# A change to a kernel

A Trainium2 kernel in Tile for eight cores. Each change is traced through the code before it is run; then its result is given, and at the end why.

## The inputs

From the reference program:

~~~python
kernel_name = 'mk_audio_tower_d1_tok_audfeat2048_r4_64c16b'
~~~

The reference program's inputs, by name, type and shape, before any split over the cores:

~~~text
x: bfloat16 [64, 96, 512]
L0_attn_Wq: bfloat16 [2048, 512]
L0_attn_Wk: bfloat16 [512, 512]
L0_attn_Wv: bfloat16 [512, 512]
L0_attn_Wo: bfloat16 [512, 2048]
L0_attn_qn_w: bfloat16 [128]
L0_attn_kn_w: bfloat16 [128]
L0_ffn_w1: bfloat16 [1408, 512]
L0_ffn_w2: bfloat16 [1408, 512]
L0_ffn_w3: bfloat16 [512, 1408]
~~~

## The kernel

This version passes the check below. Lines that stand in the diff are not repeated here, as marked.

~~~python
import numpy as np
import concourse.tile as tile
from concourse import mybir
F32 = mybir.dt.float32
BF = mybir.dt.bfloat16
F16 = mybir.dt.float16
I32 = mybir.dt.int32
AF = mybir.ActivationFunctionType
OP = mybir.AluOpType
AX = mybir.AxisListType
GRP = [list(range(8))]
R8 = ("core_a", "core_b", "hbm")
def input_shard_spec():
    return {
        "x": (R8, None, None),
        "L0_attn_Wq": (R8, None),
        "L0_attn_Wk": (("core_a", "core_b"), "hbm"),
        "L0_attn_Wv": (R8, None),
        "L0_attn_Wo": (None, R8),
        "L0_ffn_w1": ("hbm", ("core_a", "core_b")),
# ... lines 21 to 43 stand in the diff
    ident_d = nc.inline_tensor(ident_np.astype(bf), name="identc")
    mk = np.zeros((32, 640), np.float32)
    for t in range(32):
        mk[t, t:128:32] = 1.0
        for r in range(16):
            mk[t, 128 + 32 * r + t + 1 : 128 + 32 * r + 32] = -3.0e38
    mask_d = nc.inline_tensor(mk.astype(bf), name="maskc")
    bo = np.zeros((128, 4), np.float32)
    for b in range(4):
        bo[32 * b : 32 * b + 32, b] = 1.0
    bo_d = nc.inline_tensor(bo.astype(bf), name="blkones")
    x = ins["x"]
    out = outs[0]
    from contextlib import ExitStack
    with ExitStack() as es:
        cp = es.enter_context(tc.sbuf_pool(name="cp", bufs=1))
        wk = es.enter_context(tc.sbuf_pool(name="wk", bufs=2))
        psS = es.enter_context(tc.psum_pool(name="psS", bufs=2))
        psG = es.enter_context(tc.psum_pool(name="psG", bufs=2))
        def bigps(name, dt=F32, n=512):
            return psS.tile([128, 2, n], dt, name=name, tag="S")
        def psA(shape, name, dt=F32):
            return psG.tile(shape, dt, name=name, tag="GA")
        def psB(shape, name, dt=F32):
            return psG.tile(shape, dt, name=name, tag="GB")
        PS = (psA, psB)
# ... lines 70 to 80 stand in the diff
        nc.vector.memset(onesf[:], 1.0)
        om = cp.tile([128, 128], BF, name="om")
        nc.vector.memset(om[:], 1.0 / 512)
        nhalf = cp.tile([128, 16], F32, name="nhalf")
        nc.vector.memset(nhalf[:], -0.5)
        vT = cp.tile([128, 4, 8, 33], BF, name="vT")
        nc.vector.memset(vT[:, :, :, 32:33], 1.0)
        pg = cp.tile([128, 4], F32, name="pg")
# ... lines 89 to 100 stand in the diff
            nc.sync.dma_start(out=xt[32 * i : 32 * i + 32, g], in_=x[b].rearrange("(w c) t -> c w t", w=3))
        for b in range(8):
            ldx(b)
        nc.scalar.dma_start(out=wqn[:], in_=ins["L0_attn_Wq"].rearrange("(a p) f -> p a f", p=128))
# ... lines 105 to 112 stand in the diff
        I = ident[:, 0, :]
# ... lines 114 to 131 stand in the diff
                shared_outs=[eA[:], eG[:], eO[:], eF[0][:], eF[1][:], e3[:], *[t[:] for r in ey for t in r]],
                sems=10,
            )
        )
        S = cc.sems
# ... lines 137 to 148 stand in the diff
            for d in range(4):
# ... lines 150 to 285 stand in the diff
            rc = wk.tile([128, 4, 1], F32, name="rcs", bufs=1)
            nc.vector.reciprocal(rc[:], po[:, :, 32:33])
            nc.vector.tensor_tensor(hT[g][:, :, 32 * i : 32 * i + 32], po[:, :, 0:32], rc[:].to_broadcast([128, 4, 32]), OP.mult)
        def layernorm(g, src, y):
            ps = PS[g]
            pm = ps([128, 128], "pm")
            for d in range(4):
                nc.tensor.matmul(pm[:], om[:], src[:, d, :], start=(d == 0), stop=(d == 3))
            xc = wk.tile([128, 4, 128], BF, name="xc")
# ... lines 295 to 316 stand in the diff
                        if hb < 4:
                            hd = 4 * hb + j
                            w = eA[:, hd // 2, d * 256 + (hd % 2) * 128 : d * 256 + (hd % 2) * 128 + 128]
# ... lines 320 to 394 stand in the diff
                ctx = wk.tile([128, 16, 4, 32], F16, name="ctx1", tag="pT")
            for b in range(4):
                pc = ps([128, 16, 32], "pc")
                sl = slice(32 * b, 32 * b + 32)
                for gg in range(4):
                    nc.tensor.matmul(pc[:, 4 * gg : 4 * gg + 4, :], v[sl, gg, :], pTa[sl, gg, :], start=True, stop=True)
                if b % 2 == 0:
# ... lines 402 to 418 stand in the diff
                p = bigps("pf")
                for w in range(2):
                    wv = eF[w][:].rearrange("p (d h) f -> p d (h f)", d=4)
# ... lines 422 to 473 stand in the diff
~~~

## The check

Each version is built for the chip and then run in the instruction-level simulator with its race detector on. The run must end, and the outputs must be finite and agree with the reference within bounds. A version can fail by a data race, a semaphore race, a deadlock, NaN or inf, wrong values, a read of memory that it has not written, or a refusal by the build. The simulator fills memory that was never written with NaN and refuses most reads of bytes that still belong to an earlier tile. Tile gives a tile its slot at its first write; tiles of one tag take their slots in the order in which the code first writes them, while other ready work may be reordered; a deadlock over slots is found when the kernel is built.

## Change 1, to the kernel above

~~~diff
--- before.py
+++ after.py
@@ -21,23 +21,19 @@
         "L0_ffn_w2": ("hbm", ("core_a", "core_b")),
         "L0_ffn_w3": (R8, None),
     }
-def _rope_mats():
+def _rope_tab():
     inv = 1.0 / 10000.0 ** (np.arange(0, 128, 2, dtype=np.float32) / 128)
-    m = np.zeros((128, 32, 128), np.float32)
-    i = np.arange(64)
-    for t in range(32):
-        f = (np.float32(t) * inv).astype(np.float32)
-        c, s = np.cos(f), np.sin(f)
-        m[i, t, i] = c
-        m[i + 64, t, i + 64] = c
-        m[i + 64, t, i] = -s
-        m[i, t, i + 64] = s
+    f = (np.arange(32, dtype=np.float32)[None, :] * inv[:, None]).astype(np.float32)
+    c, s = np.cos(f), np.sin(f)
+    m = np.zeros((128, 32, 2), np.float32)
+    m[0:64, :, 0], m[0:64, :, 1] = c, s
+    m[64:128, :, 0], m[64:128, :, 1] = -s, c
     return m
 def kernel(tc, ins, outs):
     import ml_dtypes
     nc = tc.nc
     bf = ml_dtypes.bfloat16
-    rope_d = nc.inline_tensor(_rope_mats().reshape(128, 4096).astype(np.float16), name="ropec")
+    rope_d = nc.inline_tensor(_rope_tab().reshape(128, 64).astype(np.float16), name="ropec")
     ident_np = np.zeros((128, 256), np.float32)
     ident_np[:, 0:128] = np.eye(128)
     ident_np[:, 128:256] = 2 * np.eye(128)
@@ -70,11 +66,13 @@
         wu = cp.tile([128, 1], F32, name="wu")
         nc.vector.memset(wu[:], 0.0)
         wu2 = cp.tile([128, 1], F32, name="wu2")
-        nc.scalar.activation(wu2[:], wu[:], AF.Exp)
         ident = cp.tile([128, 2, 128], BF, name="ident")
         mask = cp.tile([32, 640], BF, name="mask")
         bones = cp.tile([128, 4], BF, name="bones")
-        sx = wk.tile([128, 2, 2, 512], BF, name="sx", tag="rope", bufs=1)
+        rtab = cp.tile([128, 32, 2], F16, name="rtab")
+        rdiag = cp.tile([128, 64], F16, name="rdiag")
+        rope = cp.tile([128, 32, 2, 64], F16, name="rope")
+        ropev = rope[:].rearrange("p t a f -> p t (a f)")
         ones = cp.tile([128, 128], BF, name="ones")
         nc.vector.memset(ones[:], 1.0)
         onesf = cp.tile([128, 128], F32, name="onesf")
@@ -89,12 +87,11 @@
         nc.vector.memset(pg[:], 0.0)
         xt = cp.tile([128, 2, 3, 512], BF, name="xt")
         xq, xk, xv = xt[:, :, 0, :], xt[:, :, 1, :], xt[:, :, 2, :]
-        wqn = cp.tile([128, 2, 512], BF, name="wqn")
+        wqn = cp.tile([128, 2, 512], BF, name="wqn", tag="wq")
         wkn = cp.tile([128, 256], BF, name="wkn")
         wvn = cp.tile([64, 512], BF, name="wvn")
         w12n = cp.tile([88, 2, 8, 128], BF, name="w12n")
-        w3n = cp.tile([64, 1408], BF, name="w3n")
-        won = cp.tile([128, 4, 256], BF, name="won")
+        won = cp.tile([128, 4, 256], BF, name="won", tag="wo")
         nw = cp.tile([128, 2], BF, name="nw")
         def ldx(b):
             g, i = divmod(b, 4)
@@ -105,8 +102,10 @@
         nc.scalar.dma_start(out=ident[:], in_=ident_d[:, :].rearrange("p (a f) -> p a f", a=2))
         nc.scalar.dma_start(out=wkn[:], in_=ins["L0_attn_Wk"][:, :])
         nc.scalar.dma_start(out=wvn[:], in_=ins["L0_attn_Wv"][:, :])
+        nc.scalar.activation(wu2[:], wu[:], AF.Exp)
+        nc.sync.dma_start(out=bones[:], in_=bo_d[:, :])
         nc.sync.dma_start(out=won[:], in_=ins["L0_attn_Wo"].rearrange("(a p) f -> p a f", p=128))
-        nc.sync.dma_start(out=bones[:], in_=bo_d[:, :])
+        nc.sync.dma_start(out=rtab[:], in_=rope_d[:, :].rearrange("p (t a) -> p t a", a=2))
         nc.sync.dma_start(out=nw[:, 0:1], in_=ins["L0_attn_qn_w"].rearrange("(p o) -> p o", o=1))
         nc.sync.dma_start(out=nw[:, 1:2], in_=ins["L0_attn_kn_w"].rearrange("(p o) -> p o", o=1))
         nc.sync.dma_start(out=mask[:], in_=mask_d[:, :])
@@ -114,18 +113,19 @@
         I2 = ident[:, 1, :]
         Ih = cp.tile([128, 128], F16, name="Ih")
         nw1 = cp.tile([128, 2], F32, name="nw1")
-        mA = cp.tile([128, 1536], BF, name="mA")
+        mA = cp.tile([128, 1536], BF, name="mA", tag="mA")
         eA = cp.tile([128, 8, 1536], BF, name="eA")
         mG = cp.tile([128, 4], F32, name="mG")
         eG = cp.tile([128, 8, 4], F32, name="eG")
         mO = cp.tile([128, 2, 512], BF, name="mO")
         eO = cp.tile([128, 8, 2, 512], BF, name="eO")
-        mF = [cp.tile([128, 704], BF, name=f"mF{w}") for w in range(2)]
+        mF1 = cp.tile([128, 704], BF, name="mF1")
         eF = [cp.tile([128, 8, 704], BF, name=f"eF{w}") for w in range(2)]
-        m3 = cp.tile([128, 11, 64], BF, name="m3")
         e3 = cp.tile([128, 8, 11, 64], BF, name="e3")
         my = [[cp.tile([128, 256], BF, name=f"my{g}{h}") for h in range(2)] for g in range(2)]
         ey = [[cp.tile([128, 8, 256], BF, name=f"ey{g}{h}") for h in range(2)] for g in range(2)]
+        gam = cp.tile([128, 4], F32, name="gam")
+        thr = cp.tile([128, 2, 4], F32, name="thr")
         cc = es.enter_context(
             tc.collective(
                 replica_groups=GRP,
@@ -137,12 +137,25 @@
         def bcast(e, m, sem, pat):
             inc = cc.remote_dma_broadcast_einops(e[:], m[:], remote_sem=sem, repeat=pat)
             cc.wait_inc(sem, inc, acquire=[e[:]])
-        def qkv_prep():
+        SC = float(1.0 / np.sqrt(32.0))
+        hT = [cp.tile([128, 4, 128], BF, name=f"hT{g}") for g in range(2)]
+        y1 = [cp.tile([128, 4, 128], F16, name=f"y1{g}") for g in range(2)]
+        vv = [cp.tile([128, 4, 128], F16, name=f"v{g}") for g in range(2)]
+        uq = [cp.tile([128, 80, 32], BF, name="uqA"), None]
+        sq = [cp.tile([128, 80, 32], BF, name="sqA"), None]
+        h2 = [cp.tile([128, 4, 128], BF, name=f"h2{g}") for g in range(2)]
+        y2 = [cp.tile([128, 4, 128], F16, name=f"y2{g}") for g in range(2)]
+        def warm(n):
+            pw = psA([128, 512], "pw")
+            for _ in range(n):
+                nc.tensor.matmul(pw[:, 0:256], om[:], onesf[:].bitcast(BF), start=True, stop=True)
+        def q_prep():
             pt = psB([128, 4, 256], "ptq", BF)
             for d in range(4):
                 for a in range(2):
                     nc.tensor.transpose(pt[:, d, a * 128 : (a + 1) * 128], wqn[:, a, d * 128 : (d + 1) * 128], I)
             nc.vector.tensor_copy(mA[:, 0:1024], pt[:].rearrange("p d f -> p (d f)"))
+        def kv_prep():
             pt = psB([128, 512], "ptk", BF)
             for d in range(2):
                 nc.tensor.transpose(pt[:, d * 128 : (d + 1) * 128], wkn[:, d * 128 : (d + 1) * 128], I)
@@ -150,136 +163,102 @@
                 nc.tensor.transpose(pt[:, 256 + d * 64 : 256 + (d + 1) * 64], wvn[:, d * 128 : (d + 1) * 128], I[0:64, 0:64])
             nc.vector.tensor_copy(mA[:, 1024:1536], pt[:])
             bcast(eA, mA, S[0], "R p f -> S p R f")
-        def late_loads():
+            w3n = cp.tile([64, 1408], BF, name="w3n", tag="wq")
             nc.vector.memset(w12n[0:1, 0, 0, 0:1], 0.0)
             nc.vector.memset(w12n[0:1, 1, 0, 0:1], 0.0)
             nc.vector.memset(w3n[0:1, 0:1], 0.0)
             nc.sync.dma_start(out=w12n[:, 0], in_=ins["L0_ffn_w1"].rearrange("(a p) f -> p a f", p=88))
             nc.sync.dma_start(out=w12n[:, 1], in_=ins["L0_ffn_w2"].rearrange("(a p) f -> p a f", p=88))
             nc.sync.dma_start(out=w3n[:], in_=ins["L0_ffn_w3"][:, :])
-        def rope_load():
-            r = wk.tile([128, 32, 128], F16, name="rope", tag="rope", bufs=1)
-            nc.sync.dma_start(out=r[:], in_=rope_d[:, :].rearrange("p (a f) -> p a f", a=32))
-            return r
-        def gamma_sums():
-            for w in range(2):
-                ab = wk.tile([88, 1024], BF, name="ab", tag="qt", bufs=1)
-                nc.scalar.activation(ab[:], w12n[:, w].rearrange("p a f -> p (a f)"), AF.Abs, accum_out=pg[0:88, w : w + 1])
-            ab = wk.tile([64, 1408], BF, name="ab3", tag="qt", bufs=1)
-            nc.scalar.activation(ab[:], w3n[:], AF.Abs, accum_out=pg[0:64, 2:3])
-            pgt = psB([128, 4], "pgt")
-            nc.tensor.matmul(pgt[:], onesf[:], pg[:], start=True, stop=True)
-            nc.vector.tensor_copy(mG[:], pgt[:])
-            bcast(eG, mG, S[1], "R p f -> S p R f")
+            return w3n
+        def rope_build():
+            nc.vector.tensor_tensor(rdiag[:], ident[:, 0, 0:64], ident[:, 0, 64:128], OP.add)
+            for c in range(4):
+                sl = slice(8 * c, 8 * c + 8)
+                nc.gpsimd.tensor_tensor(
+                    rope[:, sl],
+                    rdiag[:].unsqueeze(1).unsqueeze(1).to_broadcast([128, 8, 2, 64]),
+                    rtab[:, sl].unsqueeze(3).to_broadcast([128, 8, 2, 64]),
+                    OP.mult,
+                )
         def wo_prep():
             pt = psB([128, 2, 512], "pto", BF)
             for i in range(2):
                 for a in range(4):
                     nc.tensor.transpose(pt[:, i, a * 128 : (a + 1) * 128], won[:, a, i * 128 : (i + 1) * 128], I)
             nc.vector.tensor_copy(mO[:], pt[:])
-            bcast(eO, mO, S[2], "R p d f -> S p R d f")
-        def ffn_prep():
-            gam = cp.tile([128, 4], F32, name="gam")
-            nc.vector.tensor_reduce(gam[:], eG[:].rearrange("p r f -> p f r"), AX.X, OP.add)
-            thr = cp.tile([128, 2, 4], F32, name="thr")
-            n = 1.0 / (1408 * 512)
-            nc.vector.tensor_scalar(thr[:, 0, :], gam[:], 0.5 * n, 0.5e-8, OP.mult, OP.add)
-            nc.vector.tensor_scalar(thr[:, 1, :], gam[:], -0.5 * n, -0.5e-8, OP.mult, OP.add)
-            for w in range(2):
-                t = wk.tile([88, 8, 128], BF, name="qt", tag="qt", bufs=1)
-                nc.vector.tensor_scalar(t[:], w12n[:, w], thr[0:88, 0, w : w + 1], None, OP.is_gt)
-                nc.vector.tensor_scalar(w12n[:, w], w12n[:, w], thr[0:88, 1, w : w + 1], None, OP.is_lt)
-                nc.vector.tensor_tensor(t[:], w12n[:, w], t[:], OP.subtract)
-                pt = bigps(f"ptw{w}", BF, 352)
-                ptv = pt[:].rearrange("p a f -> p (a f)")
-                for a in range(8):
-                    nc.tensor.transpose(ptv[:, a * 88 : (a + 1) * 88], t[:, a, :], I[0:88, 0:88])
-                nc.vector.tensor_copy(mF[w][:], ptv)
-                bcast(eF[w], mF[w], S[3 + w], "R p f -> S p R f")
-            q3 = wk.tile([64, 1408], BF, name="q3", tag="qt", bufs=1)
-            nc.vector.tensor_scalar(q3[:], w3n[:], thr[0:64, 0, 2:3], None, OP.is_gt)
-            nc.vector.tensor_scalar(w3n[:], w3n[:], thr[0:64, 1, 2:3], None, OP.is_lt)
-            nc.vector.tensor_tensor(q3[:], w3n[:], q3[:], OP.subtract)
-            pt = bigps("ptw3", BF, 352)
-            ptv = pt[:].rearrange("p a f -> p (a f)").rearrange("p (a f) -> p a f", f=64)
-            for a in range(11):
-                nc.tensor.transpose(ptv[:, a, :], q3[:, a * 128 : (a + 1) * 128], I[0:64, 0:64])
-            nc.vector.tensor_copy(m3[:], ptv)
-            bcast(e3, m3, S[5], "R p a f -> S p R a f")
         def vtrans(g):
             pt = psB([128, 4, 128], f"ptv{g}", BF)
             for sb in range(4):
                 nc.tensor.transpose(pt[:, sb, :], xv[:, g, sb * 128 : (sb + 1) * 128], I)
             nc.vector.tensor_copy(vT[:, :, 4 * g : 4 * g + 4, 0:32], pt[:].rearrange("p s (b c) -> p s b c", b=4))
-        SC = float(1.0 / np.sqrt(32.0))
-        hT = [cp.tile([128, 4, 128], BF, name=f"hT{g}") for g in range(2)]
-        y1 = [cp.tile([128, 4, 128], F16, name=f"y1{g}") for g in range(2)]
-        uq = [None, None]
-        sq = [None, None]
-        vv = [cp.tile([128, 4, 128], F16, name=f"v{g}") for g in range(2)]
-        uq[0] = cp.tile([128, 80, 32], BF, name="uqA")
-        sq[0] = cp.tile([128, 80, 32], BF, name="sqA")
+        mb = cp.tile([128, 4], BF, name="mb")
+        fl = cp.tile([1, 1], I32, name="fl")
         def bound():
+            pn = psA([128, 2, 2, 16], "pn")
             for g in range(2):
-                nc.gpsimd.tensor_tensor(sx[:, g], xt[:, g, 0:2, :], xt[:, g, 0:2, :], OP.mult)
-            pn = psA([128, 2, 2, 4, 4], "pn")
+                sx = wk.tile([128, 2, 512], BF, name="sx", tag="qt", bufs=2)
+                nc.vector.tensor_tensor(sx[:], xt[:, g, 0:2, :], xt[:, g, 0:2, :], OP.mult)
+                for w in range(2):
+                    for tb in range(4):
+                        nc.tensor.matmul(pn[:, g, w, 4 * tb : 4 * tb + 4], sx[:, w, tb * 128 : (tb + 1) * 128], bones[:], start=True, stop=True)
+                nc.vector.tensor_reduce(mb[:, 2 * g : 2 * g + 2], pn[:, g], AX.X, OP.max)
+                yield
+            pm = psA([1, 2, 2, 128], "pmb")
             for g in range(2):
                 for w in range(2):
-                    for tb in range(4):
-                        nc.tensor.matmul(pn[:, w, g, tb, :], sx[:, g, w, tb * 128 : (tb + 1) * 128], bones[:], start=True, stop=True)
-            mb = cp.tile([128, 2], BF, name="mb")
-            nc.vector.tensor_reduce(mb[:], pn[:].rearrange("p w g t b -> p w (g t b)"), AX.X, OP.max)
-            pm = psA([1, 2, 128], "pmb")
-            for w in range(2):
-                nc.tensor.matmul(pm[:, w, :], mb[:, w : w + 1], I, start=True, stop=True)
+                    nc.tensor.matmul(pm[:, w, g, :], mb[:, 2 * g + w : 2 * g + w + 1], I, start=True, stop=True)
             m2 = cp.tile([1, 2], F32, name="m2")
-            nc.vector.tensor_reduce(m2[:], pm[:], AX.X, OP.max)
+            nc.vector.tensor_reduce(m2[:], pm[:].rearrange("p w g f -> p w (g f)"), AX.X, OP.max)
             m3_ = cp.tile([1, 1], F32, name="m3_")
             nc.vector.tensor_tensor(m3_[:], m2[:, 0:1], m2[:, 1:2], OP.mult)
-            fl = cp.tile([1, 1], I32, name="fl")
             nc.vector.tensor_scalar(fl[:], m3_[:], 50000.0, None, OP.is_le)
-            return fl
-        def tok(pr):
+            yield
+        pTs, pos = {}, {}
+        def s_tile(n):
+            pr, sb = divmod(n, 4)
             g, i0 = divmod(2 * pr, 4)
-            pT = wk.tile([128, 4, 2, 512], BF, name="pT")
-            for sb in range(4):
-                p = bigps("s2")
-                for j in range(2):
-                    sl = slice(32 * (i0 + j), 32 * (i0 + j) + 32)
-                    nc.tensor.matmul(p[:, j, :], xk[sl, g, sb * 128 : (sb + 1) * 128], xq[sl, g, :], start=True, stop=True)
-                nc.scalar.activation(pT[:, sb], p[:], AF.Exp, scale=SC)
-            po = psB([128, 2, 4, 33], "po")
+            if sb == 0:
+                pTs[pr] = wk.tile([128, 4, 2, 512], BF, name="pT")
+            p = bigps("s2")
+            for j in range(2):
+                sl = slice(32 * (i0 + j), 32 * (i0 + j) + 32)
+                nc.tensor.matmul(p[:, j, :], xk[sl, g, sb * 128 : (sb + 1) * 128], xq[sl, g, :], start=True, stop=True)
+            nc.scalar.activation(pTs[pr][:, sb], p[:], AF.Exp, scale=SC)
+        def pv(n):
+            pr, sb = divmod(n, 4)
+            g, i0 = divmod(2 * pr, 4)
+            if sb == 0:
+                pos[pr] = psB([128, 2, 4, 33], "po")
+            po, pT = pos[pr], pTs[pr]
             for j in range(2):
                 for tb in range(4):
-                    for sb in range(4):
-                        nc.tensor.matmul(po[:, j, tb, :], pT[:, sb, j, tb * 128 : (tb + 1) * 128], vT[:, sb, 2 * pr + j, :], start=(sb == 0), stop=(sb == 3))
-            rc = wk.tile([128, 2, 4, 1], F32, name="rc")
-            nc.vector.reciprocal(rc[:], po[:, :, :, 32:33])
-            for j in range(2):
-                i = i0 + j
-                nc.vector.tensor_tensor(hT[g][:, :, 32 * i : 32 * i + 32], po[:, j, :, 0:32], rc[:, j].to_broadcast([128, 4, 32]), OP.mult)
+                    first = sb == 0 and j == 0 and tb == 0
+                    nc.tensor.matmul(po[:, j, tb, :], pT[:, sb, j, tb * 128 : (tb + 1) * 128], vT[:, sb, 2 * pr + j, :], start=first, stop=(sb == 3), skip_group_check=True)
+            if sb == 3:
+                rc = wk.tile([128, 2, 4, 1], F32, name="rc")
+                nc.vector.reciprocal(rc[:], po[:, :, :, 32:33])
+                for j in range(2):
+                    i = i0 + j
+                    nc.vector.tensor_tensor(hT[g][:, :, 32 * i : 32 * i + 32], po[:, j, :, 0:32], rc[:, j].to_broadcast([128, 4, 32]), OP.mult)
         def tok_slow(b):
             g, i = divmod(b, 4)
             qs, ks = xq[32 * i : 32 * i + 32, g, :], xk[32 * i : 32 * i + 32, g, :]
             mx = wk.tile([128, 4], F32, name="mx", bufs=1)
-            for h in range(2):
-                p = bigps("s1")
-                for j in range(2):
-                    tb = 2 * h + j
-                    nc.tensor.matmul(p[:, j, :], qs[:, tb * 128 : (tb + 1) * 128], ks, start=True, stop=True)
-                nc.vector.tensor_reduce(mx[:, 2 * h : 2 * h + 2], p[:], AX.X, OP.max, negate=True)
+            for tb in range(4):
+                p = psA([128, 512], "s1")
+                nc.tensor.matmul(p[:], qs[:, tb * 128 : (tb + 1) * 128], ks, start=True, stop=True)
+                nc.vector.tensor_reduce(mx[:, tb : tb + 1], p[:], AX.X, OP.max, negate=True)
             dg = wk.tile([128, 4, 128], BF, name="dg", bufs=1)
             for tb in range(4):
                 nc.vector.tensor_scalar(dg[:, tb, :], I, mx[:, tb : tb + 1], None, OP.mult)
-            pT = wk.tile([128, 4, 512], BF, name="pTs", tag="pT")
-            for h in range(2):
-                p = bigps("s2")
-                for j in range(2):
-                    sb = 2 * h + j
-                    nc.tensor.matmul(p[:, j, :], ks[:, sb * 128 : (sb + 1) * 128], qs, start=True, stop=False)
-                    nc.tensor.matmul(p[:, j, :], ones[:], dg[:].rearrange("p a f -> p (a f)"), start=False, stop=True)
-                nc.scalar.activation(pT[:, 2 * h : 2 * h + 2, :], p[:], AF.Exp, scale=SC)
-            po = psB([128, 4, 33], "po")
+            pT = wk.tile([128, 4, 512], BF, name="pTs", tag="ctx", bufs=1)
+            for sb in range(4):
+                p = psA([128, 512], "s3")
+                nc.tensor.matmul(p[:], ks[:, sb * 128 : (sb + 1) * 128], qs, start=True, stop=False)
+                nc.tensor.matmul(p[:], ones[:], dg[:].rearrange("p a f -> p (a f)"), start=False, stop=True)
+                nc.scalar.activation(pT[:, sb, :], p[:], AF.Exp, scale=SC)
+            po = psB([128, 4, 33], "pos")
             for tb in range(4):
                 for sb in range(4):
                     nc.tensor.matmul(po[:, tb, :], pT[:, sb, tb * 128 : (tb + 1) * 128], vT[:, sb, b, :], start=(sb == 0), stop=(sb == 3))
@@ -295,22 +274,56 @@
             nc.vector.tensor_tensor(xc[:], src[:], pm[:].unsqueeze(1).to_broadcast([128, 4, 128]), OP.subtract)
             s2 = wk.tile([128, 4, 128], BF, name="s2q")
             nc.vector.tensor_tensor(s2[:], xc[:], xc[:], OP.mult)
-            pv = ps([128, 1], "pv")
+            yield
+            pv_ = ps([128, 1], "pv")
             for d in range(4):
-                nc.tensor.matmul(pv[:], s2[:, d, :], om[:, 0:1], start=(d == 0), stop=(d == 3))
+                nc.tensor.matmul(pv_[:], s2[:, d, :], om[:, 0:1], start=(d == 0), stop=(d == 3))
             va = wk.tile([128, 1], F32, name="va")
-            nc.vector.tensor_scalar(va[:], pv[:], 1e-5, None, OP.add)
+            nc.vector.tensor_scalar(va[:], pv_[:], 1e-5, None, OP.add)
             rs = wk.tile([128, 1], F32, name="rs")
             nc.gpsimd.tensor_tensor(rs[:], va[:], nhalf[:, 0:1], OP.pow)
+            yield
             dg = wk.tile([128, 128], BF, name="dgl")
             nc.vector.tensor_scalar(dg[:], I, rs[:], None, OP.mult)
             pb = ps([128, 128], "pbl")
             nc.tensor.matmul(pb[:], ones[:], dg[:], start=True, stop=True)
             nc.vector.tensor_tensor(y[:], xc[:], pb[:].unsqueeze(1).to_broadcast([128, 4, 128]), OP.mult)
+            yield
+        krs, rqs = {}, {}
         def qkv(g):
             ps = PS[g]
             y = y1[g]
-            for hb in [4, 0, 1, 2, 3]:
+            if g == 1:
+                uq[1] = wk.tile([128, 80, 32], BF, name="uqB", tag="pT")
+                sq[1] = wk.tile([128, 80, 32], BF, name="sqB", tag="pT")
+            u, s2 = uq[g], sq[g]
+            st = {}
+            def kchain(n):
+                if n == 0:
+                    pss = bigps("pssk")
+                    for kg in range(4):
+                        nc.tensor.matmul(pss[:, 1, kg : kg + 1], s2[:, 64 + 4 * kg : 68 + 4 * kg, :], ones[:, 0:1], start=True, stop=True)
+                    for t in range(32):
+                        nc.tensor.matmul(pss[:, 0, t * 16 : t * 16 + 16], ropev[:, t, :], u[:, 64:80, t], start=True, stop=True)
+                    ss = wk.tile([128, 4], F32, name="ssk")
+                    nc.vector.tensor_scalar(ss[:], pss[:, 1, 0:4], 1.0 / 128, 1e-6, OP.mult, OP.add)
+                    rk = wk.tile([128, 4], F32, name="rk")
+                    nc.gpsimd.tensor_tensor(rk[:], ss[:], nhalf[:, 0:4], OP.pow)
+                    st["kr0"] = wk.tile([128, 16, 32], F16, name="kr0", bufs=1)
+                    nc.scalar.copy(st["kr0"][:], pss[:, 0, :].rearrange("p (t h) -> p h t", h=16))
+                    st["rk"] = rk
+                elif n == 1:
+                    dk = wk.tile([128, 4, 128], F16, name="dk", bufs=1)
+                    for kg in range(4):
+                        nc.vector.tensor_scalar(dk[:, kg, :], I, st["rk"][:, kg : kg + 1], None, OP.mult)
+                    st["dk"] = dk
+                else:
+                    prk = bigps("prk")
+                    nc.tensor.matmul(prk[:, 0, :], ones[:], st["dk"][:].rearrange("p a f -> p (a f)"), start=True, stop=True)
+                    kr = wk.tile([128, 16, 32], F16, name="kr")
+                    nc.vector.tensor_tensor(kr[:].rearrange("p h t -> p (h t)"), st["kr0"][:].rearrange("p h t -> p (h t)"), prk[:, 0, :], OP.mult)
+                    krs[g] = kr
+            for n, hb in enumerate([4, 0, 1, 2, 3]):
                 p = ps([128, 4, 128], "pq")
                 for j in range(4):
                     for d in range(4):
@@ -320,75 +333,75 @@
                         else:
                             w = eA[:, 2 * j + d // 2, 1024 + (d % 2) * 128 : 1152 + (d % 2) * 128]
                         nc.tensor.matmul(p[:, j, :], w, y[:, d, :], start=(d == 0), stop=(d == 3))
+                    if j == 1:
+                        yield
                 c = 0 if hb < 4 else 1
                 src = p[:].rearrange("p h (b t) -> p h b t", b=4)
                 pat = "p (b h) t -> p h b t" if hb < 4 else "p (h b) t -> p h b t"
                 sl = slice(16 * hb, 16 * hb + 16)
-                nc.vector.tensor_scalar(uq[g][:, sl, :].rearrange(pat, b=4), src, nw1[:, c : c + 1], None, OP.mult)
-                nc.scalar.activation(sq[g][:, sl, :].rearrange(pat, b=4), src, AF.Square)
+                if g == 1 and n % 2 == 1:
+                    nc.scalar.activation(u[:, sl, :].rearrange(pat, b=4), src, AF.Copy, scale=nw1[:, c : c + 1])
+                else:
+                    nc.vector.tensor_scalar(u[:, sl, :].rearrange(pat, b=4), src, nw1[:, c : c + 1], None, OP.mult)
+                nc.scalar.activation(s2[:, sl, :].rearrange(pat, b=4), src, AF.Square)
+                if 1 <= n <= 3:
+                    kchain(n - 1)
+                yield
             pvv = ps([128, 512], "pvv")
             for d in range(4):
                 nc.tensor.matmul(pvv[:], y[:, d, :], eA[:, :, 1280 + d * 64 : 1344 + d * 64], start=(d == 0), stop=(d == 3))
             nc.scalar.copy(vv[g][:].rearrange("p g d -> p (g d)"), pvv[:])
-        def attn_a(g):
+            yield
+        def attn(g):
             ps = PS[g]
-            u, s2 = uq[g], sq[g]
-            pss = ps([128, 20], "pss")
-            for kg in range(4):
-                nc.tensor.matmul(pss[:, kg : kg + 1], s2[:, 64 + 4 * kg : 68 + 4 * kg, :], ones[:, 0:1], start=True, stop=True)
+            u, s2, v = uq[g], sq[g], vv[g]
+            pss = ps([128, 16], "pss")
             for k in range(16):
-                nc.tensor.matmul(pss[:, 4 + k : 5 + k], s2[:, 4 * k : 4 * k + 4, :], ones[:, 0:1], start=True, stop=True)
-            ss = wk.tile([128, 20], F32, name="ss")
-            nc.vector.tensor_scalar(ss[:, 0:4], pss[:, 0:4], 1.0 / 128, 1e-6, OP.mult, OP.add)
-            nc.vector.tensor_scalar(ss[:, 4:20], pss[:, 4:20], 128e-6, None, OP.add)
-            rk = wk.tile([128, 4], F32, name="rk")
-            nc.gpsimd.tensor_tensor(rk[:], ss[:, 0:4], nhalf[:, 0:4], OP.pow)
+                nc.tensor.matmul(pss[:, k : k + 1], s2[:, 4 * k : 4 * k + 4, :], ones[:, 0:1], start=True, stop=True)
+            ss = wk.tile([128, 16], F32, name="ss")
+            nc.vector.tensor_scalar(ss[:], pss[:], 128e-6, None, OP.add)
             rq = wk.tile([128, 16, 1], F32, name="rq")
-            nc.gpsimd.tensor_tensor(rq[:].rearrange("p a o -> p (a o)"), ss[:, 4:20], nhalf[:], OP.pow)
-            pkr = ps([128, 32, 16], "pkr")
-            for t in range(32):
-                nc.tensor.matmul(pkr[:, t, :], rope[:, t, :], u[:, 64:80, t], start=True, stop=True)
-            kr0 = wk.tile([128, 16, 32], F16, name="kr0", bufs=1)
-            nc.scalar.copy(kr0[:], pkr[:].rearrange("p t h -> p h t"))
-            dk = wk.tile([128, 4, 128], F16, name="dk", bufs=1)
-            for kg in range(4):
-                nc.vector.tensor_scalar(dk[:, kg, :], I, rk[:, kg : kg + 1], None, OP.mult)
-            prk = ps([128, 512], "prk")
-            nc.tensor.matmul(prk[:], ones[:], dk[:].rearrange("p a f -> p (a f)"), start=True, stop=True)
-            kr = wk.tile([128, 16, 32], F16, name="kr")
-            nc.vector.tensor_tensor(kr[:].rearrange("p h t -> p (h t)"), kr0[:].rearrange("p h t -> p (h t)"), prk[:], OP.mult)
+            nc.gpsimd.tensor_tensor(rq[:].rearrange("p a o -> p (a o)"), ss[:], nhalf[:], OP.pow)
+            yield
             qr = wk.tile([128, 64, 32], F16, name="qr")
             for tb in range(4):
                 p = ps([128, 8, 64], "pqr")
                 for t in range(8):
-                    nc.tensor.matmul(p[:, t, :], rope[:, tb * 8 + t, :], u[:, 0:64, tb * 8 + t], start=True, stop=True)
-                nc.scalar.copy(qr[:, :, tb * 8 : tb * 8 + 8], p[:].rearrange("p t h -> p h t"))
+                    nc.tensor.matmul(p[:, t, :], ropev[:, tb * 8 + t, :], u[:, 0:64, tb * 8 + t], start=True, stop=True)
+                if tb % 2:
+                    nc.vector.tensor_copy(qr[:, :, tb * 8 : tb * 8 + 8], p[:].rearrange("p t h -> p h t"))
+                else:
+                    nc.scalar.copy(qr[:, :, tb * 8 : tb * 8 + 8], p[:].rearrange("p t h -> p h t"))
+                if tb % 2:
+                    yield
+            kr = krs[g]
             psc = ps([128, 16, 32], "psc")
             nc.tensor.matmul(psc[:].rearrange("p a s -> p (a s)"), mask[:, 0:128], mask[:, 128:640], start=True, stop=False)
             for k in range(16):
                 nc.tensor.matmul(psc[:, k, :], qr[:, 4 * k : 4 * k + 4, :], kr[:, k, :], start=False, stop=(k == 15))
-            return psc, rq
-        def attn_b(g, psc, rq):
-            ps = PS[g]
-            v = vv[g]
             mx = wk.tile([128, 16, 1], F32, name="mxa")
             nc.vector.tensor_reduce(mx[:].rearrange("p a o -> p (a o)"), psc[:], AX.X, OP.max)
             sc = wk.tile([128, 16, 32], F32, name="sc", bufs=1)
             nc.vector.tensor_tensor(sc[:], psc[:], mx[:].to_broadcast([128, 16, 32]), OP.subtract)
+            yield
             nc.vector.tensor_tensor(sc[:], sc[:], rq[:].to_broadcast([128, 16, 32]), OP.mult)
-            nc.scalar.activation(sc[:], sc[:], AF.Exp)
+            ex = wk.tile([128, 16, 32], F16, name="ex")
+            nc.scalar.activation(ex[:], sc[:], AF.Exp)
+            yield
             sm = wk.tile([128, 16, 1], F32, name="sm")
-            nc.vector.tensor_reduce(sm[:].rearrange("p a o -> p (a o)"), sc[:], AX.X, OP.add)
+            nc.vector.tensor_reduce(sm[:].rearrange("p a o -> p (a o)"), ex[:], AX.X, OP.add)
             rc = wk.tile([128, 16, 1], F32, name="rca")
             nc.vector.reciprocal(rc[:], sm[:])
             pb = wk.tile([128, 16, 32], F16, name="pb")
-            nc.vector.tensor_tensor(pb[:], sc[:], rc[:].to_broadcast([128, 16, 32]), OP.mult)
+            nc.vector.tensor_tensor(pb[:], ex[:], rc[:].to_broadcast([128, 16, 32]), OP.mult)
+            yield
             ppt = ps([128, 4, 128], "ppt", F16)
             pbv = pb[:].rearrange("p (g b) s -> p g (b s)", g=4)
             for gg in range(4):
                 nc.tensor.transpose(ppt[:, gg, :], pbv[:, gg, :], Ih[:])
             pTa = wk.tile([128, 4, 128], F16, name="pTa")
             nc.vector.tensor_copy(pTa[:], ppt[:])
+            yield
             if g == 0:
                 ctx = wk.tile([128, 16, 4, 32], F16, name="ctx", bufs=1)
             else:
@@ -402,17 +415,18 @@
                     nc.vector.tensor_copy(ctx[:, :, b, :], pc[:])
                 else:
                     nc.scalar.copy(ctx[:, :, b, :], pc[:])
+                if b % 2:
+                    yield
             po = ps([128, 4, 128], "pwo")
             cv = ctx[:].rearrange("p h b t -> p h (b t)")
             for D in range(4):
                 for hd in range(16):
                     nc.tensor.matmul(po[:, D, :], eO[:, hd // 2, hd % 2, D * 128 : (D + 1) * 128], cv[:, hd, :], start=(hd == 0), stop=(hd == 15))
-            h2 = wk.tile([128, 4, 128], BF, name="h2")
-            nc.vector.tensor_tensor(h2[:], po[:], hT[g][:], OP.add)
-            y2 = wk.tile([128, 4, 128], F16, name="y2")
-            layernorm(g, h2, y2)
-            return h2, y2
-        def ffn(g, h2, y2):
+                if D < 3:
+                    yield
+            nc.vector.tensor_tensor(h2[g][:], po[:], hT[g][:], OP.add)
+            yield
+        def ffn(g):
             hid = wk.tile([128, 12, 128], F16, name="hid")
             for ab in range(3):
                 na = min(4, 11 - 4 * ab)
@@ -422,52 +436,143 @@
                     for j in range(na):
                         a = 4 * ab + j
                         for d in range(4):
-                            nc.tensor.matmul(p[:, w, j * 128 : (j + 1) * 128], wv[:, d, 128 * a : 128 * a + 128], y2[:, d, :], start=(d == 0), stop=(d == 3))
-                th = wk.tile([128, 512], F32, name="th", bufs=1)
+                            nc.tensor.matmul(p[:, w, j * 128 : (j + 1) * 128], wv[:, d, 128 * a : 128 * a + 128], y2[g][:, d, :], start=(d == 0), stop=(d == 3))
+                    if w == 0:
+                        yield
+                th = wk.tile([128, 512], F16, name="th", bufs=1)
                 nc.scalar.activation(th[:, 0 : na * 128], p[:, 0, 0 : na * 128], AF.Tanh, scale=-0.5)
                 nc.vector.scalar_tensor_tensor(hid[:, 4 * ab : 4 * ab + na].rearrange("p a f -> p (a f)"), th[:, 0 : na * 128], 1.0, p[:, 1, 0 : na * 128], OP.add, OP.mult)
+                yield
             for h in range(2):
                 p = PS[g]([128, 256], "py")
                 for d in range(2):
-                    nc.tensor.matmul(p[:, d * 128 : (d + 1) * 128], h2[:, 2 * h + d, :], I2, start=(d == 0), stop=False, skip_group_check=True)
+                    nc.tensor.matmul(p[:, d * 128 : (d + 1) * 128], h2[g][:, 2 * h + d, :], I2, start=(d == 0), stop=False, skip_group_check=True)
                 for a in range(11):
                     nc.tensor.matmul(p[:], hid[:, a, :], e3[:, 4 * h : 4 * h + 4, a, :], start=False, stop=(a == 10), skip_group_check=True)
                 nc.scalar.mul(my[g][h][:], p[:], 0.5)
                 bcast(ey[g][h], my[g][h], S[6 + 2 * g + h], "R p f -> S p R f")
                 ov = out.rearrange("(r g b) t (h d) -> g h (b t) r d", r=8, g=2, h=2)[g, h]
                 nc.sync.dma_start(out=ov, in_=ey[g][h][:])
-        qkv_prep()
+                yield
+        def gather_ffn():
+            ab = wk.tile([88, 1024], BF, name="ab", tag="qt", bufs=2)
+            nc.scalar.activation(ab[:], w12n[:, 0].rearrange("p a f -> p (a f)"), AF.Abs, accum_out=pg[0:88, 0:1])
+            nc.vector.tensor_reduce(pg[0:88, 1:2], w12n[:, 1].rearrange("p a f -> p (a f)"), AX.X, OP.add, apply_absolute_value=True)
+            ab = wk.tile([64, 1408], BF, name="ab3", tag="qt", bufs=2)
+            nc.scalar.activation(ab[:], w3n[:], AF.Abs, accum_out=pg[0:64, 2:3])
+            yield
+            pgt = bigps("pgt")
+            nc.tensor.matmul(pgt[:, 0, 0:4], onesf[:], pg[:], start=True, stop=True)
+            nc.vector.tensor_copy(mG[:], pgt[:, 0, 0:4])
+            bcast(eG, mG, S[1], "R p f -> S p R f")
+            bcast(eO, mO, S[2], "R p d f -> S p R d f")
+            yield
+            nc.vector.tensor_reduce(gam[:], eG[:].rearrange("p r f -> p f r"), AX.X, OP.add)
+            n = 1.0 / (1408 * 512)
+            nc.vector.tensor_scalar(thr[:, 0, :], gam[:], 0.5 * n, 0.5e-8, OP.mult, OP.add)
+            nc.vector.tensor_scalar(thr[:, 1, :], gam[:], -0.5 * n, -0.5e-8, OP.mult, OP.add)
+            yield
+            for w in range(2):
+                t = wk.tile([88, 8, 128], BF, name="qt", tag="qt", bufs=2)
+                nc.vector.tensor_scalar(t[:], w12n[:, w], thr[0:88, 0, w : w + 1], None, OP.is_gt)
+                nc.vector.tensor_scalar(w12n[:, w], w12n[:, w], thr[0:88, 1, w : w + 1], None, OP.is_lt)
+                nc.vector.tensor_tensor(t[:], w12n[:, w], t[:], OP.subtract)
+                yield
+                pt = bigps(f"ptw{w}", BF, 352)
+                ptv = pt[:].rearrange("p a f -> p (a f)")
+                for a in range(8):
+                    nc.tensor.transpose(ptv[:, a * 88 : (a + 1) * 88], t[:, a, :], I[0:88, 0:88])
+                mF = mF1 if w else cp.tile([128, 704], BF, name="mF0", tag="mA")
+                nc.vector.tensor_copy(mF[:], ptv)
+                bcast(eF[w], mF, S[3 + w], "R p f -> S p R f")
+                yield
+            q3 = wk.tile([64, 1408], BF, name="q3", tag="qt", bufs=2)
+            nc.vector.tensor_scalar(q3[:], w3n[:], thr[0:64, 0, 2:3], None, OP.is_gt)
+            nc.vector.tensor_scalar(w3n[:], w3n[:], thr[0:64, 1, 2:3], None, OP.is_lt)
+            nc.vector.tensor_tensor(q3[:], w3n[:], q3[:], OP.subtract)
+            yield
+            pt = bigps("ptw3", BF, 352)
+            ptv = pt[:].rearrange("p a f -> p (a f)").rearrange("p (a f) -> p a f", f=64)
+            for a in range(11):
+                nc.tensor.transpose(ptv[:, a, :], q3[:, a * 128 : (a + 1) * 128], I[0:64, 0:64])
+            m3 = cp.tile([128, 11, 64], BF, name="m3", tag="wo")
+            nc.vector.tensor_copy(m3[:], ptv)
+            bcast(e3, m3, S[5], "R p a f -> S p R a f")
+            yield
+        E = mybir.EngineType
+        es.enter_context(tc.manual_schedule(engines={E.PE, E.Activation, E.DVE, E.Pool, E.SP}))
+        B0 = bound()
+        LN = [layernorm(g, hT[g], y1[g]) for g in range(2)]
+        LM = [layernorm(g, h2[g], y2[g]) for g in range(2)]
+        Q = [qkv(g) for g in range(2)]
+        G = gather_ffn()
+        st = {"b": B0, "l": LN[0], "L": LN[1], "m": LM[0], "M": LM[1], "q": Q[0], "Q": Q[1], "g": G}
+        st["a"], st["A"], st["f"], st["F"] = attn(0), attn(1), ffn(0), ffn(1)
+        def go(order):
+            for c in order:
+                if c != " ":
+                    next(st[c], None)
+        s_tile(0)
+        s_tile(1)
+        q_prep()
+        s_tile(2)
+        w3n = kv_prep()
         vtrans(0)
-        tok(0)
-        late_loads()
+        pv(0)
+        s_tile(3)
+        go("b")
+        pv(1)
+        s_tile(4)
         nc.vector.tensor_copy(Ih[:], I)
         nc.vector.tensor_scalar(nw1[:], nw[:], 1.0, None, OP.add)
+        rope_build()
+        go("b")
+        pv(2)
+        s_tile(5)
+        go("b")
+        pv(3)
+        s_tile(6)
         wo_prep()
-        fl = bound()
-        rope = rope_load()
-        tok(1)
-        layernorm(0, hT[0], y1[0])
+        pv(4)
+        s_tile(7)
         vtrans(1)
-        tok(2)
-        qkv(0)
-        tok(3)
-        layernorm(1, hT[1], y1[1])
-        tc.mark_branch_hint_location("unsafe", "LikelyTaken")
+        pv(5)
+        s_tile(8)
+        pv(6)
+        s_tile(9)
+        pv(7)
         safe = nc.values_load(fl[0:1, 0:1], min_val=0, max_val=1)
-        with tc.If(safe == 0, label="unsafe"):
-            for b in range(8):
+        with tc.If(safe == 0):
+            for b in range(4):
                 tok_slow(b)
-            for g in range(2):
-                layernorm(g, hT[g], y1[g])
-            qkv(0)
-        gamma_sums()
-        a0 = attn_a(0)
-        uq[1] = wk.tile([128, 80, 32], BF, name="uqB", tag="pT")
-        sq[1] = wk.tile([128, 80, 32], BF, name="sqB", tag="pT")
-        qkv(1)
-        ffn_prep()
-        h0 = attn_b(0, *a0)
-        a1 = attn_a(1)
-        ffn(0, *h0)
-        h1 = attn_b(1, *a1)
-        ffn(1, *h1)
+        go("l")
+        s_tile(10)
+        pv(8)
+        go("l")
+        s_tile(11)
+        pv(9)
+        go("l")
+        s_tile(12)
+        pv(10)
+        go("q")
+        s_tile(13)
+        pv(11)
+        go("q")
+        s_tile(14)
+        pv(12)
+        go("q")
+        s_tile(15)
+        pv(13)
+        go("q")
+        pv(14)
+        go("q")
+        pv(15)
+        with tc.If(safe == 0):
+            for b in range(4, 8):
+                tok_slow(b)
+        go("g q L q g q L q L q q q a")
+        go("Q a Q a g Q a Q g a Q a g Q a Q g a Q g a Q a g Q a g Q a a a a")
+        go("A m A m A m A A f A f A f A f A f A f A A A A A f M f M M F F F F F F F F")
+        for c in st:
+            for _ in st[c]:
+                print("left", c)
~~~

### Trace

1. The hunks, in order.
   - `_rope_tab` replaces the full matrices by a [128,32,2] table.
   - `rtab`, `rdiag` and `rope` become `cp` tiles; `sx` moves to tag "qt".
   - `w3n` shares tag "wq" with `wqn`, `m3` shares "wo" with `won`, and `mF0` shares "mA" with `mA`.
   - `wu2`'s Exp and the `bones` load move.
   - `bound`, `layernorm`, `qkv`, `attn`, `ffn` and `gather_ffn` become generators. `tok` splits into `s_tile` and `pv`.
   - `po` uses one start flag per bank. `tok_slow` takes its PSUM from GA/GB and its SBUF tile `pTs` from "ctx".
   - The k chain moves into `qkv`, on tag S.
   - A `manual_schedule` fixes the order of five engines, and the `If` becomes two.

2. Rope values. `rdiag` is `ident[:, 0, 0:64]` plus `ident[:, 0, 64:128]`, so row p has its one at column p mod 64. The product gives rope[p,t,a,f] = rdiag[p,f]·rtab[p,t,a].
   - Row 5: column 5 holds cos, and a=1, f=5 (column 69) holds sin.
   - Row 69: column 5 holds -sin, column 69 holds cos.
   - The old matrix had m[i+64,t,i] = -s and m[i,t,i+64] = s, so the values match. The table's flat order (t a) matches the DMA's `"p (t a) -> p t a"`.
   - The Pool operands are all SBUF. The four slices cover t = 0..31 before `kchain(0)` reads `ropev`.

3. `po` accumulation. The tile is 2·4·33·4 = 1056 bytes, inside one bank. Does a single start suffice for eight groups?
   - At sb=0, j=0, tb=0 the start clears the bits over the bank and all four quadrants (M=128). The other seven regions find clear bits and overwrite.
   - At sb=1..3 all eight add. The Trainium skill's PSUM page names this idiom: `first_mm` on the first matmul only, groups in disjoint columns.
   - Nothing else writes that bank between `pv(0)` and `pv(3)`, since the tile holds its slot.

4. Bound. `pn[:, g]` is [128,2,16] and reduces to `mb[:, 2g:2g+2]`. The matmuls read column 2g+w into `pm[:, w, g, :]`, and the final maximum runs over (g f). All four columns are written by the second "b", and the third reads them. `fl` is written there too, before `values_load`. The values agree with the old bound.

5. Slots in the token phase, in fixed order.
   - GB, up to the first `If`: ptq, ptk, ptv0, po0, pto, po1, ptv1. When `pto` is written, `ptv0` has been copied; po1 comes after `pv(3)` finishes po0.
   - pT (2 slots): pTs[2] begins at `s_tile(8)`, after `pv(3)`; pTs[3] at `s_tile(12)`, after `pv(7)`. uqB and sqB come after `pv(15)`.
   - S: each `s_tile` is drained by its own Exp, so the third tile waits only on an earlier instruction.

6. The `If` blocks. The first covers b=0..3 after `pv(7)`, so `hT[0]` is complete before "l" reads it. The second covers b=4..7 after `pv(15)`, before the first "L".
   - Five "q" steps precede the second block: hb=4 takes two, hb=0 two, hb=1 one. A half-filled `pq` therefore holds one GA bank across it. Can `tok_slow` run with one GA slot?
   - Each `s1` ends with its `tensor_reduce` and each `s3` with its Exp before the next needs a slot. Slots come from a free pool, so the second bank can serve every one. `pos` is in GB, where po3 is finished.
   - pTs lies in "ctx", whose later user is `attn(0)`.

7. Q/attn/G order. Q[0] has 11 yields; 5+7 calls finish it. G has nine and gets 2+7. Q[1] has 11 and gets 11, so its `vv[1]` is written before attn(1). attn(0) has 13 and gets 15; attn(1) gets 15; each ffn has 8 and gets 8. LN and LM get three each.
   - `h2[0]` is written at the thirteenth "a", before "m"; y2[0] is complete after three m, before the first "f". `h2[1]` precedes "M".
   - `krs[0]` comes at n=3 (the eighth q), before the third "a". `kr0` and `dk`, one slot each, are consumed by Q[0] before Q[1] begins.
   - ffn's `p` holds one S slot over a yield; A uses GB only. `ctx1` (tag pT) needs uqB or sqB released, and their last reads are earlier in attn(1).

8. Shared SBUF tags. `w3n` is written after `q_prep`'s transposes of `wqn`, and the tile release orders it. `m3` follows `wo_prep`'s reads of `won`. For `mF0` onto `mA`: the broadcast reads `mA`, and is a remote send still reading when DVE writes `mF0`? The tile release depends on all accessors of `mA`, the broadcast included. In addition, `mF0` needs `thr`, which needs `eG` from every core, issued far later. How the send's completion is tracked is not printed.

9. Space. Rope swaps 8192 bytes for 8192. Growth: rtab and rdiag 256, qt 2816, ex 2048, some small tiles. Savings: w3n about 2048, mF0 1408, m3 1408, th 1024. The total does not grow.

10. Other operands. `AF.Copy` with `scale=nw1` takes a [128,1] pointer, which ACTIVATE allows. `ex` is F16 of values at most 1, and `sm` sums into F32. The absolute-value reduce on DVE writes F32 to `pg[0:88, 1:2]`, beside the ACT column. `gather_ffn` reads kernel-scope `w3n`, bound by `w3n = kv_prep()` before the first "g". The two `qr` copy engines write disjoint columns.

11. Cross-core order. Every broadcast lies outside the `If`s and in the same order on all cores: S[0], S[1], S[2], S[3], S[4], S[5], then outputs. Each wait follows its own core's send, so no cycle forms even when cores branch differently.

12. Weighing. No printed line gives a certain fault. The riskiest access is `mF0` over `mA`, closed by the release that depends on the broadcast; next is GA with `pq` live in the second `If`, closed by the free-pool slot. Residual doubt lies in builder calls whose code is not printed. The forecast is a pass.

Verdict before the run: it passes the check (chance of passing: 70 in 100).

### Result

The version deadlocked.

~~~text
concourse.bass_interp.DeadlockException: Deadlock detected!
Tile s1_849 (needed by I-847, BassTileConditionalBlock from kernel.py::570) is waiting for a slot of tag 'GA' of pool 'psG' (bufs=2); only 1 of that tag's slots is held (by pq_826), but this control-flow block can't start until as many are free as its body uses.
If the tiles on a line above must be live at the same time, raise bufs= for their tag or give some of them another tag.
Core 0, ins I-1069, InstActivation from kernel.py::459 deadlocked waiting for instruction I-847, BassTileConditionalBlock from kernel.py::570 to start in instruction I-1069
Core 0, ins I-1070, InstTensorReduce from kernel.py::460 deadlocked waiting for instruction I-847, BassTileConditionalBlock from kernel.py::570 to start in instruction I-1070
Core 0, ins I-1072, InstActivation from kernel.py::462 deadlocked waiting for instruction I-1069, InstActivation from kernel.py::459 to start in instruction I-1072
Core 0, ins I-1073, InstMatmult from kernel.py::335 deadlocked waiting for instruction I-847, BassTileConditionalBlock from kernel.py::570 to start in instruction I-1073
Core 0, ins I-1074, InstMatmult from kernel.py::335 deadlocked waiting for instruction I-1073, InstMatmult from kernel.py::335 to start in instruction I-1074
Core 0, ins I-1075, InstMatmult from kernel.py::335 deadlocked waiting for instruction I-1074, InstMatmult from kernel.py::335 to start in instruction I-1075
Core 0, ins I-1078, InstMatmult from kernel.py::335 deadlocked waiting for ins
~~~

## Trying a fix

The message says that the conditional block I-847 (kernel.py::570) cannot start: it needs as many free GA slots as its body uses, and `pq_826` holds one of two. The later lines, cut at the end, queue behind it. `qkv` yields at `j == 1` and again after the copies, so an odd count of steps leaves `pq` open. Five `go("q")` precede the second `If`: hb=4 and hb=0 finish, hb=1 stands half-filled, and its remaining matmuls come after the block. The body's repeated `s1` and `s3` tiles take both slots, so step 6's single free slot is not enough. The fifth call, before `pv(15)`, sets this off. The repair needs an even count there; dropping it leaves 4 + 7 = 11 calls, exactly the 11 yields. The first `If` has no open `pq`, `pn` or `po`.

~~~diff
--- before.py
+++ after.py
@@ -566,5 +566,4 @@
         go("q")
         pv(14)
-        go("q")
         pv(15)
         with tc.If(safe == 0):
~~~

Four calls close both `pq` tiles before the second block, so GA is wholly free, and GB is free once po3 is read. The eleventh call, before the first "a", still writes `vv[0]`; `krs[0]` comes at the eighth. No tile is added, so space is unchanged. The remaining risk is a second fault hidden by the build stop, above all in the shared send buffer `mA` or the long interleaved order; no printed line shows one. Chance of passing: 80 in 100.

The patched version passed the check.

The run confirms that closing `pq` before the second block removes the deadlock, and the check found no second fault behind it; the patched version was not run on a chip. The patch cures the fault. It gives up the start of hb=1 between `pv(14)` and `pv(15)`, and the spare twelfth "q" call. "an odd count of steps leaves `pq` open" is false for the eleventh: hb takes ten, and `pvv` the last.

## Why change 1 failed

A Tile `If` is scheduled as one unit, and the message adds that this one starts only when as many slots of tag 'GA' are free as its body uses. Before the change, `qkv(0)` ran as one whole call ahead of the only `If`, so none of its GA tiles stayed open across the block.

On a chip. The build stops while the instructions are being ordered, so no program exists and nothing reaches a chip.

The trace in hindsight. Step 6 reached the exact place and closed it wrongly. It answered its own question with "the second bank can serve every one", which treats a block's tiles as taking slots one at a time, as straight-line tiles do.

That was not checked against how conditional blocks are scheduled: code outside an `If` cannot be interleaved with code inside it. On that footing a tile open on both sides, with a tag that the body also uses, had to be checked; that the block waits for both slots at once is shown by the message. Its counts were right, and bufs=2, the `yield` at `j == 1` and `psA` in `tok_slow` were all printed.

Step 12 repeats the false answer as "closed by the free-pool slot". The counts of step 7 stand: Q[0] has 5·2+1 = 11 yields, so one of its 5+7 calls was spare, and the patched version spends none.

To carry over. When straight-line code is split into generators around a Tile `If`, list the tiles whose uses lie on both sides of the block, and check that every tag the body uses still has free at once as many slots as the body takes.
